# A change to a kernel

A Trainium2 kernel in Tile for eight cores. Each change is traced through the code before it is run; then its result is given, and at the end why.

## The inputs

From the reference program:

~~~python
kernel_name = 'mk_early_fusion_d1_tok_img256_r4_0d6dc0'
~~~

The reference program's inputs, by name, type and shape, before any split over the cores:

~~~text
x: bfloat16 [2, 64, 128, 64]
txt: bfloat16 [2, 128, 64]
L0_tok_W: bfloat16 [64, 1152]
L0_attn_W_qkv: bfloat16 [64, 192]
L0_attn_b_qkv: bfloat16 [192]
L0_attn_W_out: bfloat16 [64, 64]
L0_attn_b_out: bfloat16 [64]
L0_ffn_ln1_w: bfloat16 [64]
L0_ffn_ln2_w: bfloat16 [64]
L0_ffn_wq: bfloat16 [64, 64]
L0_ffn_wk: bfloat16 [32, 64]
L0_ffn_wv: bfloat16 [32, 64]
L0_ffn_wo: bfloat16 [64, 64]
L0_ffn_router_w: bfloat16 [8, 64]
L0_ffn_w1: bfloat16 [8, 170, 64]
L0_ffn_w2: bfloat16 [8, 64, 170]
L0_ffn_w3: bfloat16 [8, 170, 64]
~~~

## The kernel

This version passes the check below. Parts that the changes do not touch are left out, as marked.

~~~python
import numpy as np
import ml_dtypes
from concourse import mybir
import concourse.bass as bass
BF = mybir.dt.bfloat16
F32 = mybir.dt.float32
FR = mybir.dt.float32r
H16 = mybir.dt.float16
I32 = mybir.dt.int32
ET = mybir.EngineType
ALU = mybir.AluOpType
ACTF = mybir.ActivationFunctionType
AX = mybir.AxisListType
GROUPS = [list(range(8))]
NE, HID = 8, 170
ROUNDS = [[0, 2], [1, 3, 7], [4, 5, 6, 8]]
def input_shard_spec():
    return {}
def _width(kb):
    return 144 - 16 * kb
def _tables():
    bf = ml_dtypes.bfloat16
# ... lines 23 to 58 left out
    for i in range(8):
# ... lines 60 to 73 left out
        for k in range(128):
# ... lines 75 to 80 left out
            pc[i, k, 116] = 16 * (k // 2) + 2 * i + k % 2
    return t0, t1, t2, kpos, pc, 1 / fac
SAFE2 = 80.0 ** 2
PAIRS = [(0, 2), (4, 6), (1, 3), (5, 7)]
def kernel(tc, ins, outs):
    nc = tc.nc
    V, S, T, G, SY = nc.vector, nc.scalar, nc.tensor, nc.gpsimd, nc.sync
# ... lines 88 to 98 left out
    MAN = {ET.PE, ET.Activation, ET.DVE}
    redo, redo2 = tc.alloc_semaphore("redo"), tc.alloc_semaphore("redo2")
    with tc.sbuf_pool(name="sb", bufs=1) as sb:
        def tile(name, shape, dt=BF):
            return sb.tile(shape, dt, name=name)
# ... lines 104 to 107 left out
        SHIFT = tile("SHIFT", [128, 1], F32)
        EP38 = tile("EP38", [128, 1], F32)
        FZ = tile("FZ", [128, 512])
# ... lines 111 to 114 left out
        GS = tile("GS", [8, 512])
        MK = tile("MK", [128, 9, 128], F32)
        PC = tile("PC", [128, 120], F32)
        X = tile("X", [128, 2, 16, 64])
        XL = tile("XL", [128, 2, 64])
        TX = tile("TX", [32, 64])
        Wqkv = tile("Wqkv", [64, 192])
        Wout = tile("Wout", [64, 64])
        BQ = tile("BQ", [128, 192])
        BV = tile("BV", [64, 1])
        BO = tile("BO", [64, 1])
        LN = tile("LN", [128, 2])
        WQ3 = tile("WQ3", [128, 64])
        WO = tile("WO", [64, 64])
        RW = tile("RW", [8, 64])
        WA = tile("WA", [128, 8, 2, 64])
        WB = tile("WB", [64, 8, 2, 64])
        W2 = tile("W2", [64, 8, 192])
        WS = tile("WS", [128, 2, 64])
        HT = tile("HT", [128, 3, 128], F32)
        QC = tile("QC", [64, 2, 32])
        YNC = tile("YNC", [64, 2, 2, 128], H16)
        RK = tile("RK", [128, 3, 2, 4, 16], H16)
        RQ = tile("RQ", [128, 3, 2, 2, 4, 16], H16)
        VA = tile("VA", [128, 2, 9, 96], FR)
        ONE = tile("ONE", [128, 1])
        WOP = tile("WOP", [64, 2, 2, 32])
        OUT = tile("OUT", [128, 128])
        OUTC = tile("OUTC", [16, 128])
        PL1 = tile("PL1", [64, 2, 66])
        IDR = tile("IDR", [128, 128], FR)
        IDH = tile("IDH", [128, 128], H16)
        IDF = tile("IDF", [128, 128], F32)
        IDD = tile("IDD", [128, 64], F32)
        ZS = tile("ZS", [64, 64], FR)
        KQ = tile("KQ", [128, 2], F32)
        RHS1 = tile("RHS1", [128, 320], F32)
        RHS2 = tile("RHS2", [64, 192], F32)
        CVO = tile("CVO", [64, 1], F32)
        BQF = tile("BQF", [128, 192], F32)
        WO2 = tile("WO2", [64, 2, 64])
        RWT = tile("RWT", [64, 8], F32)
# ... lines 157 to 159 left out
        with tc.manual_schedule(engines=MAN | {ET.SP}):
# ... lines 161 to 167 left out
            W = ins["L0_tok_W"]
# ... lines 169 to 209 left out
            for nm, s in (("L0_ffn_w1", 0), ("L0_ffn_w3", 1)):
                w = ins[nm].rearrange("(j k) h c -> h j k c", k=2)
                for k in range(2):
                    sl = s if k == 0 else 1 - s
                    SY.dma_start(out=WA[:, k::2, sl, :], in_=w[0:128, :, k, :])
                    SY.dma_start(out=WB[0:42, k::2, sl, :], in_=w[128:170, :, k, :])
            G.tensor_copy(IDR[:], ident)
            G.tensor_copy(IDD[0:64, :], TB1[0:64, 0:64])
            G.tensor_copy(IDD[64:128, :], TB1[64:128, 64:128])
            G.tensor_copy(IDF[:], ident)
            G.tensor_copy(IDH[:], ident)
            G.memset(ONE[:], 1.0)
# ... lines 222 to 230 left out
            G.tensor_copy(WOP[:, :, :, 0:16], WO[:].rearrange("p (g a d) -> p a g d", a=2, g=2))
            G.tensor_copy(ZS[:], TB1[0:64, 256:320])
            pp_cm = tc.psum_pool(name="p1", bufs=1)
            pp = pp_cm.__enter__()
            def pa(shape, dt=F32, tag="a", bufs=2):
                return pp.tile(shape, dt, tag=tag, bufs=bufs, name=tag)
            wtile = [pp.tile([128, 512], F32, tag="warm", bufs=1, name="warm")]
            def warm(*cols):
                for n in cols:
                    T.matmul(wtile[0][:, 0:n], lhsT=FZ[:, 0:128], rhs=FZ[:, 0:n], start=True, stop=True, skip_group_check=True)
            warm(*[512] * 6)
            WP = pa([128, 8, 64])
            WSP = pa([128, 64])
# ... lines 244 to 249 left out
            T.matmul(WSP[64:128, 63:64], lhsT=Wl[:], rhs=Cs[0:18, 0:1], start=True, stop=True)
            warm(512, 512, 256)
            WE = tile("WE", [128, 8, 2, 64])
            S.activation(WE[:, :, 0, :], WP[:], ACTF.Copy, scale=unscale)
            V.scalar_tensor_tensor(WE[:, 0:4, 1, :], in0=WP[:, 0:4], scalar=unscale, in1=WE[:, 0:4, 0, :], op0=ALU.mult, op1=ALU.subtract)
            V.scalar_tensor_tensor(WE[:, 4:8, 1, :], in0=WP[:, 4:8], scalar=unscale, in1=WE[:, 4:8, 0, :], op0=ALU.mult, op1=ALU.subtract)
# ... lines 256 to 258 left out
            HP = [pa([128, 128]), pa([128, 128])]
            def tokens(n, p0, p1):
                for p in range(p0, p1):
                    T.matmul(HP[n][:], lhsT=WE[:, p].rearrange("q a o -> q (a o)"), rhs=X[:, :, 8 * n + p, :], start=p == 0, stop=n == 0 and p == 7)
# ... lines 263 to 275 left out
            tokens(1, 0, 8)
            T.matmul(HP[1][:], lhsT=WS[:].rearrange("q a o -> q (a o)"), rhs=XL[:], start=False, stop=True)
            S.copy(RHS1[:, 128:192], w_ps[:, 128:192])
            TXP = pa([64, 32], BF, tag="w", bufs=2)
# ... lines 280 to 284 left out
            T.matmul(w_psp[:], lhsT=Pd, rhs=Pm, start=True, stop=True)
            warm(512, 512)
            V.tensor_copy(RHS1[:, 192:256], w_ps3[:])
            V.tensor_scalar(RHS1[:, 256:320], w_psp[:], 0.125, None, op0=ALU.mult)
# ... lines 289 to 301 left out
            WQT = tile("WQT", [64, 128], F32)
            lnq = tile("lnq", [64, 1], F32)
            G.tensor_scalar(lnq[:], lnf[0:64, 0:1], 0.25, None, op0=ALU.mult)
            PS1 = [pp.tile([128, 320], F32, tag="tri", bufs=3, name="PS1") for t in range(3)]
# ... lines 306 to 312 left out
            S.activation(sqj[:], PS1[1][:, 256:320], ACTF.Square, accum_out=var[:, 1:2])
            S.activation(r1[:], var[:], ACTF.Ln, bias=EP5[:])
            S.activation(r1[:], r1[:], ACTF.Exp, scale=-0.5)
            w_ps4 = pa([64, 1], tag="w", bufs=2)
            T.matmul(w_ps4[:], lhsT=Wout[:], rhs=BV[:], start=True, stop=True)
            V.tensor_tensor(CVO[:], w_ps4[:], BO[:], op=ALU.add)
            def expert_pe(e2):
                wp = pa([128, 2, 192], BF, tag="w", bufs=2)
                for k in range(2):
                    e = 2 * e2 + k
                    T.transpose(wp[:, k, 0:128], WA[:, e].rearrange("p a c -> p (a c)"), ident)
                    T.transpose(wp[:, k, 128:192], WB[:, e].rearrange("p a c -> p (a c)"), id64)
                return wp
            def expert_copy(e2, wp):
                S.activation(W13[:, 2 * e2:2 * e2 + 2, :], wp[:], ACTF.Copy, scale=lnf[:, 1:2])
            warm(*[512] * 8)
            QKV = tile("QKV", [128, 3, 192], H16)
            S2t = tile("S2t", [128, 3, 2, 64])
# ... lines 331 to 333 left out
            BB = tile("BB", [128, 3, 64], F32)
            for t in range(3):
                S.activation(BB[:, t, :], PS1[t][:, 192:256], ACTF.Copy, scale=r1[:, t:t + 1])
            S.activation(WQT[:, 0:64].rearrange("p (a g d) -> p a g d", a=2, g=2), wt_ps[:, 0:64].rearrange("p (g a d) -> p a g d", a=2, g=2),
                         ACTF.Copy, scale=lnq[:])
            S.activation(WQT[:, 64:128], wt_ps[:, 64:128], ACTF.Copy, scale=lnf[0:64, 0:1])
            for t in range(3):
                V.scalar_tensor_tensor(S2t[:, t, 1, :], in0=QKV[:, t, 64:128], scalar=1.0, in1=QKV[:, t, 64:128], op0=ALU.mult, op1=ALU.mult, accum_out=sums[:, t, 1:2])
# ... lines 342 to 354 left out
            KV = [KVa, KVb]
            for t in range(2):
                for b in range(2):
                    sl = slice(64 * b, 64 * b + 64)
                    T.matmul(KV[b][:, 0:64], lhsT=QKV[sl, t, 128:192], rhs=K2[sl, t, :], start=t == 0, stop=False, skip_group_check=True)
            for b in range(2):
                T.matmul(KV[b][:, 0:64], lhsT=QKV[0:32, 2, 128:192], rhs=K2[0:32, 2 + b, :], start=False, stop=False, skip_group_check=True)
            for t in range(2):
                for b in range(2):
                    sl = slice(64 * b, 64 * b + 64)
                    T.matmul(KV[b][:, 64:65], lhsT=K2s[sl, t, :], rhs=ONE[sl], start=False, stop=False, skip_group_check=True)
            for b in range(2):
                T.matmul(KV[b][:, 64:65], lhsT=K2s[0:32, 2 + b, :], rhs=ONE[0:32], start=False, stop=True, skip_group_check=True)
            V.tensor_copy(PL1[:, 0, 0:65], KVa[:, 0:65])
            S.copy(PL1[:, 1, 0:65], KVb[:, 0:65])
# ... lines 370 to 378 left out
            for t in range(3):
                m = 128 if t < 2 else 32
                T.matmul(h1[t], lhsT=IDD[:], rhs=HT[:, t, 0:m], start=t < 2, stop=False, skip_group_check=True)
                T.matmul(h1[t], lhsT=BB[:, t, :], rhs=IDF[:, 0:m], start=False, stop=False, skip_group_check=True)
            for t in range(3):
                V.scalar_tensor_tensor(S2t[:, t, 0, :], in0=QKV[:, t, 0:64], scalar=1.0, in1=QKV[:, t, 0:64], op0=ALU.mult, op1=ALU.mult, accum_out=sums[:, t, 0:1])
# ... lines 385 to 388 left out
            V.tensor_scalar(den[:], sums[:, :, 0], 1e-7, 1e-12, op0=ALU.add, op1=ALU.mult)
            wp0 = expert_pe(0)
            S.activation(q4s[:], q4s[:], ACTF.Ln, bias=EP38[:])
            S.activation(q4s[:], q4s[:], ACTF.Exp, scale=0.5)
            S.copy(RHS2[:, 0:128], w_ps5[:])
            G.tensor_copy(RHS2[:, 128:192], RHS1[0:64, 256:320])
            expert_copy(0, wp0)
            V.tensor_tensor(den[:], q4s[:], den[:], op=ALU.max)
            V.reciprocal(den[:], den[:])
            Q2 = tile("Q2", [128, 3, 64])
            V.tensor_tensor(Q2[:], S2t[:, :, 0, :], den[:].unsqueeze(2).to_broadcast([128, 3, 64]), op=ALU.mult)
            QTP = pa([64, 3, 128], BF, tag="w")
# ... lines 401 to 407 left out
            for b in range(2):
                for r in range(8):
                    T.matmul(M2P[:, b, :], lhsT=EV1[:, r, 66 * b:66 * b + 64], rhs=Wout[:], start=r == 0, stop=r == 7)
            wp1 = expert_pe(1)
            ss = tile("ss", [64, 2], F32)
            EV1v = EV1[:].rearrange("p r (b f) -> p b r f", b=2)
            V.tensor_reduce(ss[:], EV1v[:, :, :, 64], axis=AX.X, op=ALU.add)
            V.tensor_scalar(ss[:], ss[:], 1e-24, 1152.0, op0=ALU.max, op1=ALU.mult)
            S.activation(ss[:], ss[:], ACTF.Ln)
            S.activation(ss[:], ss[:], ACTF.Exp, scale=-0.5)
            M2 = tile("M2", [64, 2, 64])
            V.tensor_tensor(M2[:], M2P[:], ss[:].unsqueeze(2).to_broadcast([64, 2, 64]), op=ALU.mult)
            for b in range(2):
                m2 = M2[:, b, :]
                for t in range(2):
                    T.matmul(h1[t][:, 64 * b:64 * b + 64], lhsT=m2, rhs=Q2T[:, t, 64 * b:64 * b + 64], start=False, stop=b == 1 and t == 1, skip_group_check=True)
                T.matmul(h1[2], lhsT=m2, rhs=QC[:, b, :], start=False, stop=b == 1, skip_group_check=True)
            H1T = tile("H1T", [64, 3, 128], F32)
            G.memset(H1T[:, 2, 32:128], 0.0)
            V.tensor_scalar(H1T[:, 0, :], H1P[0][:, 0:128], CVO[:, 0:1], None, op0=ALU.add)
            S.activation(H1T[:, 1, :], H1P[1][:], ACTF.Identity, bias=CVO[:, 0:1])
            V.tensor_scalar(H1T[:, 2, 0:32], H1P[0][:, 128:160], CVO[:, 0:1], None, op0=ALU.add)
            expert_copy(1, wp1)
            expert_copy(2, expert_pe(2))
            PS2 = [pp.tile([128, 192], F32, tag="tri", bufs=3, name="PS2") for t in range(3)]
            for t in range(3):
                T.matmul(PS2[t][:], lhsT=H1T[:, t, :], rhs=RHS2[:], start=True, stop=True)
            warm(*[512] * 5)
            var2 = tile("var2", [128, 3], F32)
            r2 = tile("r2", [128, 3], F32)
            sc = tile("sc", [128, 3], F32)
            for t in range(3):
                S.activation(sqj[:], PS2[t][:, 128:192], ACTF.Square, accum_out=var2[:, t:t + 1])
            S.activation(sc[:], var2[:], ACTF.Ln, bias=EP11[:], scale=1.000001)
            S.activation(sc[:], sc[:], ACTF.Exp, scale=-0.5)
            S.activation(r2[:], var2[:], ACTF.Ln, bias=EP5[:])
            S.activation(r2[:], r2[:], ACTF.Exp, scale=-0.5, bias=LN8[:])
            gx = tile("gx", [128, 3, 64], F32)
            rot = tile("rot", [128, 3, 6, 2, 2, 8], F32)
# ... lines 447 to 465 left out
            for t in range(3):
                S.activation(gx[:, t, :], PS2[t][:, 128:192], ACTF.Copy, scale=r2[:, t:t + 1])
            for b in range(1):
                wo_ps = pa([64, 2, 64], BF, tag="w", bufs=2)
# ... lines 470 to 473 left out
            T.transpose(rw_ps[:], RW[:], ident[0:8, 0:8])
            S.activation(RWT[:], rw_ps[:], ACTF.Copy, scale=lnf[0:64, 1:2])
            KTP = [pa([128, 160], H16), pa([128, 128], H16)]
            RKf = RK[:].rearrange("p t g u d -> p t (g u d)")
# ... lines 478 to 480 left out
            PL2 = tile("PL2", [128, 2, 144], H16)
            def by_query(dst, n):
                return dst[:, :, 0:128].rearrange("p b (v n) -> p n b v", n=2)[:, n]
            def by_batch(src):
                return src.rearrange("p (b v) -> p b v", b=2)
            V.tensor_copy(by_query(PL2, 0), by_batch(KTP[0][:, 0:128]))
            S.copy(by_query(PL2, 1), by_batch(KTP[1][:]))
            V.tensor_copy(PL2[:, :, 128:144], by_batch(KTP[0][:, 128:160]))
            EV2 = tile("EV2", [128, 8, 288], H16)
            with tc.collective(replica_groups=GROUPS, shared_outs=[EV2[:]], sems=1) as cc:
                (s2,) = cc.sems
                n = cc.remote_dma_broadcast_einops(EV2[:], PL2[:].rearrange("p a f -> p (a f)"), remote_sem=s2, repeat="R p f -> S p R f")
                cc.wait_inc(s2, n, acquire=[EV2[:]])
            kq2 = tile("kq2", [128, 18, 16], F32)
            n2 = tile("n2", [128, 18], F32)
            G.tensor_tensor(kq2[:, 0:6, :], kf[:].rearrange("p t g d -> p (t g) d"), kf[:].rearrange("p t g d -> p (t g) d"), op=ALU.mult)
            RQv = RQ[:].rearrange("p t a g u d -> p t (a g) u d")
            V.tensor_copy(RQv[:, :, :, 0, :], qf[:])
            S.copy(RQv[:, :, :, 1, :], qf[:])
            V.tensor_tensor(RQv[:, :, :, 2, :], qf[:], RQv[:, :, :, 0, :], op=ALU.subtract)
            V.tensor_reduce(n2[:, 0:6], kq2[:, 0:6, :], axis=AX.X, op=ALU.add)
            G.tensor_tensor(kq2[:, 6:18, :], qf[:].rearrange("p t h d -> p (t h) d"), qf[:].rearrange("p t h d -> p (t h) d"), op=ALU.mult)
            V.tensor_reduce(KQ[:, 0:1], n2[:, 0:6], axis=AX.X, op=ALU.max)
            QT = tile("QT", [128, 2, 2, 144], H16)
            warm(512, 512)
            RQf = RQ[:].rearrange("p t a g u d -> p t a (g u d)")
            QP = [pa([128, 320], H16), pa([128, 256], H16)]
            for a in range(2):
                T.transpose(QP[0][:, 128 * a:128 * a + 128], RQf[:, 0, a, :], IDH[:])
                T.transpose(QP[1][:, 128 * a:128 * a + 128], RQf[:, 1, a, :], IDH[:])
                T.transpose(QP[0][:, 256 + 32 * a:288 + 32 * a], RQf[0:32, 2, a, :], IDH[0:32, 0:32])
            for a in range(2):
                V.tensor_copy(by_query(QT[:, :, a, :], 0), by_batch(QP[0][:, 128 * a:128 * a + 128]))
                S.copy(by_query(QT[:, :, a, :], 1), by_batch(QP[1][:, 128 * a:128 * a + 128]))
                V.tensor_copy(QT[:, :, a, 128:144], by_batch(QP[0][:, 256 + 32 * a:288 + 32 * a]))
            w2q = pa([128, 4, 64], BF, tag="w", bufs=2)
            for j, (ea, eb) in enumerate(PAIRS):
                T.transpose(w2q[0:64, j, :], W2[:, ea, 128:192], id64)
                T.transpose(w2q[64:128, j, :], W2[:, eb, 128:192], id64)
            V.tensor_copy(W2B[:], w2q[:])
            w2p = pa([128, 8, 64], BF, tag="w", bufs=2)
            for e in range(8):
                T.transpose(w2p[:, e, :], W2[:, e, 0:128], id64)
            S.copy(W2A[:], w2p[:])
            expert_copy(3, expert_pe(3))
            warm(512, 512)
            EVK = tile("EVK", [128, 8], F32)
            with tc.collective(replica_groups=GROUPS, shared_outs=[EVK[:]], sems=1) as cc:
                (s4,) = cc.sems
                n = cc.remote_dma_broadcast_einops(EVK[:].unsqueeze(2), KQ[:, 0:1], remote_sem=s4, repeat="R p f -> S p R f")
                cc.wait_inc(s4, n, acquire=[EVK[:]])
            pp_cm.__exit__(None, None, None)
            pp_cm = tc.psum_pool(name="p2", bufs=1)
            pp = pp_cm.__enter__()
            G.memset(VA[:, 0].bitcast(F32), 0.0)
            G.memset(VA[:, 1].bitcast(F32), 0.0)
            G.memset(VA[:, :, :, 16:17].bitcast(F32), 1.0)
            G.memset(VA[:, :, :, 80:81].bitcast(F32), 1.0)
            G.memset(YNC[:], 0.0)
            G.dma_start(out=MK[:].rearrange("p k f -> p (k f)"), in_=kp_d[:, :].to_broadcast([128, 1152]))
            KT = tile("KT", [128, 2, 9, 128], H16)
            def kt_copy(eng, b, k0, k1):
                (eng.copy if eng is S else eng.tensor_copy)(
                    KT[:, b, k0:k1, :].rearrange("p k (r u) -> p k r u", u=16),
                    EV2[:, :, 144 * b + 16 * k0:144 * b + 16 * k1].rearrange("p r (k u) -> p k r u", u=16))
# ... lines 546 to 550 left out
            wtile[0] = pp.tile([128, 512], F32, tag="warm", bufs=1, name="warm")
            YP = [pp.tile([64, 2, 144], F32, name="YP%d" % b) for b in range(2)]
            SP_, PT, OFF = {}, {}, {}
            def scores(b, rd):
                sp = pp.tile([128, 2, 512], F32, name="sp", tag="sp", bufs=2)
                off, offs = 0, []
                for kb in ROUNDS[rd]:
                    w = _width(kb)
                    for g in range(2):
                        T.matmul(sp[:, g, off:off + 2 * w], lhsT=KT[64 * g:64 * g + 64, b, kb, :],
                                 rhs=QT[64 * g:64 * g + 64, b, :, 16 * kb:144], start=True, stop=True)
                    offs.append(off)
                    off += 2 * w
                SP_[b, rd], OFF[b, rd] = sp, (offs, off)
            def probs(b, rd):
                offs, used = OFF[b, rd]
                pt = sb.tile([128, 2, 512], FR, name="pt", tag="pt", bufs=3)
                S.activation(pt[:, :, 0:used], SP_[b, rd][:, :, 0:used], ACTF.Exp, bias=SHIFT[:])
                for kb, o in zip(ROUNDS[rd], offs):
                    blk = pt[:, :, o:o + 2 * _width(kb)].rearrange("p g (a q) -> p g a q", a=2)[:, :, :, 0:16]
                    V.tensor_tensor(blk, blk, PC[:, 98:114].unsqueeze(1).unsqueeze(1).to_broadcast([128, 2, 2, 16]), op=ALU.mult)
                PT[b, rd] = pt
            def values(b):
                vp = pp.tile([128, 9, 32], F32, name="vp", tag="m", bufs=1)
                for kb in range(9):
                    T.matmul(vp[:, kb, :], lhsT=KT[:, b, kb, :], rhs=TB1[:, 320:352], start=True, stop=True)
                V.tensor_copy(VA[:, b].rearrange("p k (g c) -> p k g c", c=16)[:, :, 0::4, :], vp[:].rearrange("p k (g c) -> p k g c", g=2))
            def outputs(b, rd):
                for kb, o in zip(ROUNDS[rd], OFF[b, rd][0]):
                    w = _width(kb)
                    for g in (1, 0):
                        T.matmul(YP[b][0:64 if g else 32, :, 16 * kb:144], lhsT=VA[:, b, kb, 32 * g:32 + 64 * g], rhs=PT[b, rd][:, g, o:o + 2 * w],
                                 start=(kb, g) == (0, 1), stop=(kb, g) == (8, 0), skip_group_check=True)
            YN = tile("YN", [64, 2, 2, 144], H16)
            YS = tile("YS", [64, 2, 2, 144], FR)
            ZR = tile("ZR", [64, 2, 2, 144], F32)
            def normalise(b):
                zpt = pp.tile([64, 2, 144], F32, name="zp", tag="m", bufs=1)
                zp = [zpt[:, 0, :], wtile[0][0:64, 0:144]]
                for a in range(2):
                    V.tensor_copy(YS[:, b, a, :], YP[b][:, a, :])
                    T.matmul(zp[a], lhsT=ZS[:], rhs=YS[:, b, a, :], start=True, stop=True)
                    S.activation(ZR[:, b, a, :], zp[a], ACTF.Ln)
                for a in range(2):
                    S.activation(ZR[:, b, a, :], ZR[:, b, a, :], ACTF.Exp, scale=-1.0)
                    V.tensor_tensor(YN[:, b, a, :], YS[:, b, a, :], ZR[:, b, a, :], op=ALU.mult)
            KQ2 = tile("KQ2", [128, 2], F32)
            kqm = tile("kqm", [1, 2], F32)
            safe = tile("safe", [1, 1], I32)
            order = [(b, rd) for b in range(2) for rd in range(3)]
            scores(*order[0])
            scores(*order[1])
            values(0)
            for k in range(6):
                probs(*order[k])
                if k + 2 < 6:
                    scores(*order[k + 2])
                if k == 1:
                    V.tensor_reduce(n2[:, 6:18], kq2[:, 6:18, :], axis=AX.X, op=ALU.add)
                    V.tensor_reduce(KQ2[:, 1:2], n2[:, 6:18], axis=AX.X, op=ALU.max)
                    V.tensor_reduce(KQ2[:, 0:1], EVK[:], axis=AX.X, op=ALU.max)
                if k == 1:
                    values(1)
                if k == 3:
                    V.tensor_reduce(kqm[:], kqt[:], axis=AX.X, op=ALU.max)
                    V.tensor_tensor(kqm[:, 0:1], kqm[:, 0:1], kqm[:, 1:2], op=ALU.mult)
                    V.tensor_scalar(safe[:], kqm[:, 0:1], SAFE2, None, op0=ALU.is_le)
                if k == 5:
                    is_safe = nc.values_load(safe[:], min_val=0, max_val=1)
                outputs(*order[k])
                if k == 5:
                    normalise(0)
                if k == 2:
                    kqt = pp.tile([1, 2, 128], F32, name="kqt", tag="m", bufs=1)
                    for u in range(2):
                        T.matmul(kqt[:, u, :], lhsT=KQ2[:, u:u + 1], rhs=IDF[:], start=True, stop=True)
            s8 = pp.tile([128, 2, 512], F32, name="s8", tag="sp", bufs=2)
            s8v = s8[:].rearrange("p a (k f) -> p (a k) f", f=128)
            s1_ = pp.tile([128, 288], F32, name="s1_", tag="m", bufs=1)
            MKC = tile("MKC", [16, 9, 128], F32)
            junk = tile("junk", [128, 8, 128], F32)
            RM = [tile("RM0", [128, 2, 4, 2], F32), tile("RMC", [16, 2, 4, 2], F32)]
            NM = [tile("NM0", [128, 2, 4], F32), tile("NMC", [16, 2, 4], F32)]
            NMT = tile("NMT", [4, 2, 144], F32)
            NB = tile("NB", [128, 2, 2, 2, 144], F32)
            ptr = tile("ptr", [128, 2, 512], FR)
            count = [0]
            def do(eng, method, *args, wait=True, **kw):
                if count[0] and wait:
                    eng.wait_ge(redo, count[0])
                getattr(eng, method)(*args, **kw).then_inc(redo, 1)
                count[0] += 1
            count2 = [0]
            def do2(eng, method, *args, wait=True, **kw):
                if count2[0] and wait:
                    eng.wait_ge(redo2, count2[0])
                getattr(eng, method)(*args, **kw).then_inc(redo2, 1)
                count2[0] += 1
            with tc.If(is_safe < 1):
                with tc.tile_critical(name="rowmax"):
# ... lines 651 to 653 left out
                    for b in range(2):
                        for g in range(2):
                            sl = slice(64 * g, 64 * g + 64)
                            for a in range(2):
                                for u, (q0, m, mk) in enumerate(((0, 128, MK), (128, 16, MKC))):
                                    for h in range(2):
                                        do(T, "matmul", s8[0:m, h, :], lhsT=QT[sl, b, a, q0:q0 + m], rhs=KT[sl, b, 4 * h:4 * h + 4, :], start=True, stop=True, wait=h == 0)
                                    do(T, "matmul", s1_[0:m, 0:128], lhsT=QT[sl, b, a, q0:q0 + m], rhs=KT[sl, b, 8, :], start=True, stop=True, wait=False)
                                    do(V, "tensor_tensor_reduce", junk[0:m], s8v[0:m], mk[0:m, 0:8, :], 1.0, -3.0e38, ALU.add, ALU.max, RM[u][:, a, 2 * b + g, 0:1])
                                    do(V, "tensor_tensor_reduce", junk[0:m, 0, :], s1_[0:m, 0:128], mk[0:m, 8, :], 1.0, -3.0e38, ALU.add, ALU.max, RM[u][:, a, 2 * b + g, 1:2])
                    s1v = s1_[0:4, :].rearrange("p (a q) -> p a q", a=2)
                    for u, (q0, m) in enumerate(((0, 128), (128, 16))):
                        do(V, "tensor_reduce", NM[u][:], RM[u][:], axis=AX.X, op=ALU.max, negate=True)
                        for a in range(2):
                            do(T, "matmul", s1v[:, a, q0:q0 + m], lhsT=NM[u][:, a, :], rhs=IDF[0:m, 0:m], start=True, stop=True)
                    do(V, "tensor_copy", NMT[:], s1v)
                    for b in range(2):
                        for g in range(2):
                            do(T, "matmul", s8[:, g, 0:288], lhsT=IDF[0:4, 2 * b + g:2 * b + g + 1].to_broadcast([4, 128]), rhs=NMT[:], start=True, stop=True)
                        do(V, "tensor_copy", NB[:, b].rearrange("p g a q -> p g (a q)"), s8[:, :, 0:288])
            with tc.If(is_safe < 1):
                with tc.tile_critical(name="redo"):
                    for b, rd in order:
                        offs, used = OFF[b, rd]
                        for k, (kb, o) in enumerate(zip(ROUNDS[rd], offs)):
                            w = _width(kb)
                            for g in range(2):
                                do2(T, "matmul", s8[:, g, o:o + 2 * w], lhsT=KT[64 * g:64 * g + 64, b, kb, :],
                                    rhs=QT[64 * g:64 * g + 64, b, :, 16 * kb:144], start=True, stop=True, wait=k == 0 and g == 0)
                        for kb, o in zip(ROUNDS[rd], offs):
                            sv = s8[:, :, o:o + 2 * _width(kb)].rearrange("p g (a q) -> p g a q", a=2)
                            do2(V, "tensor_tensor", sv, sv, NB[:, b, :, :, 16 * kb:144], op=ALU.add)
                        do2(V, "tensor_scalar", s8[:, :, 0:used], s8[:, :, 0:used], 0.0, None, op0=ALU.min)
                        do2(S, "activation", ptr[:, :, 0:used], s8[:, :, 0:used], ACTF.Exp)
                        for kb, o in zip(ROUNDS[rd], offs):
                            blk = ptr[:, :, o:o + 2 * _width(kb)].rearrange("p g (a q) -> p g a q", a=2)[:, :, :, 0:16]
                            do2(V, "tensor_tensor", blk, blk, PC[:, 98:114].unsqueeze(1).unsqueeze(1).to_broadcast([128, 2, 2, 16]), op=ALU.mult)
                        for k, (kb, o) in enumerate(zip(ROUNDS[rd], offs)):
                            w = _width(kb)
                            for g in (1, 0):
                                do2(T, "matmul", YP[b][0:64 if g else 32, :, 16 * kb:144], lhsT=VA[:, b, kb, 32 * g:32 + 64 * g], rhs=ptr[:, g, o:o + 2 * w],
                                    start=(kb, g) == (0, 1), stop=(kb, g) == (8, 0), skip_group_check=True, wait=k == 0 and g == 1)
                    s2v = s1_[0:64, :].rearrange("p (a q) -> p a q", a=2)
                    do2(V, "tensor_copy", YS[:, 0], YP[0][:])
                    do2(T, "matmul", s2v, lhsT=ZS[:], rhs=YS[:, 0], start=True, stop=True)
                    do2(S, "activation", ZR[:, 0], s2v, ACTF.Ln)
                    do2(S, "activation", ZR[:, 0], ZR[:, 0], ACTF.Exp, scale=-1.0)
                    do2(V, "tensor_tensor", YN[:, 0], YS[:, 0], ZR[:, 0], op=ALU.mult)
            normalise(1)
            for b in range(2):
                V.tensor_copy(YNC[:, b, :, 16 * b:16 * b + 16], YN[:, b, :, 128:144])
            op_ = pp.tile([128, 3, 64], F32, name="op_", tag="m", bufs=1)
            for n in range(2):
                for b in range(2):
                    for a in range(2):
                        T.matmul(op_[64 * b:64 * b + 64, n, :], lhsT=YN[:, b, a, n:128:2], rhs=WO2[:, a, :], start=a == 0, stop=a == 1, skip_group_check=True)
            for b in range(2):
                for a in range(2):
                    T.matmul(op_[:, 2, :], lhsT=YNC[:, b, a, :], rhs=WO2[:, a, :], start=(a, b) == (0, 0), stop=(a, b) == (1, 1), skip_group_check=True)
            xr = tile("xr", [128, 3, 64], F32)
            V.tensor_tensor(xr[:], op_[:], gx[:], op=ALU.add)
            pp_cm.__exit__(None, None, None)
            pp_cm = tc.psum_pool(name="p3", bufs=1)
            pp = pp_cm.__enter__()
            xrc = tile("xrc", [32, 64], FR)
            G.tensor_copy(xrc[:], xr[0:32, 2, :])
            wtile[0] = pp.tile([128, 2, 512], F32, name="hp", tag="hp", bufs=2)[:, 0, :]
            warm(512)
            sq = tile("sq", [128, 3, 64], F32)
            var3 = tile("var3", [128, 3], F32)
            for t in range(3):
                V.scalar_tensor_tensor(sq[:, t, :], in0=xr[:, t, :], scalar=1.0, in1=xr[:, t, :], op0=ALU.mult, op1=ALU.mult, accum_out=var3[:, t:t + 1])
            S.activation(var3[:], var3[:], ACTF.Ln, bias=EP6[:], scale=1.0 / 64)
            S.activation(var3[:], var3[:], ACTF.Exp, scale=-0.5)
            S.preload_act_table_set("silu_and_others")
            warm(512)
            fl = tile("fl", [128, 3, 64], F32)
            V.tensor_tensor(fl[:], xr[:], var3[:].unsqueeze(2).to_broadcast([128, 3, 64]), op=ALU.mult)
            acc = pp.tile([128, 4, 64], F32, name="acc")
            for t in range(2):
                T.matmul(acc[:, t, :], lhsT=H1T[0:64, t, :], rhs=IDF[0:64, 0:64], start=t == 0, stop=False, skip_group_check=True)
            for u in range(2):
                T.matmul(acc[0:16, 2 + u, :], lhsT=H1T[0:64, 2, u:32:2], rhs=IDF[0:64, 0:64], start=False, stop=False, skip_group_check=True)
            ftp = [pp.tile([64, 160], F32, name="ftp0", tag="a", bufs=3), pp.tile([64, 128], F32, name="ftp1", tag="a", bufs=3)]
            T.transpose(ftp[0][:, 0:128], fl[:, 0, :], IDF[:])
            T.transpose(ftp[0][:, 128:160], fl[0:32, 2, :], IDF[0:32, 0:32])
            T.transpose(ftp[1][:], fl[:, 1, :], IDF[:])
            for u in range(2):
                T.matmul(acc[0:16, 2 + u, :], lhsT=IDR[0:32, u:32:2], rhs=xrc[:], start=False, stop=False, skip_group_check=True)
            FT2 = tile("FT2", [128, 288])
            FTR = tile("FTR", [64, 3, 128], F32)
            G.memset(FTR[:, 2, :], 0.0)
            V.tensor_copy(FTR[:, 0, :], ftp[0][:, 0:128])
            V.tensor_copy(FTR[:, 2, 0:32], ftp[0][:, 128:160])
            S.copy(FT2[0:64, 128:256], ftp[1][:])
            S.copy(FT2[64:128, 128:256], ftp[1][:])
            V.tensor_copy(FTR[:, 1, :], ftp[1][:])
            for h in range(2):
                sl = slice(64 * h, 64 * h + 64)
                S.copy(FT2[sl, 0:128], ftp[0][:, 0:128])
                S.copy(FT2[sl, 256:288], ftp[0][:, 128:160])
            LP = pp.tile([128, 3, 8], F32, name="LP", tag="a", bufs=3)
            for t in (0, 2, 1):
                T.matmul(LP[:, t, :], lhsT=FTR[:, t, :], rhs=RWT[:], start=True, stop=True)
            mx = tile("mx", [128, 3, 8], F32)
            for t in range(3):
                V.max(mx[:, t, :], LP[:, t, :])
            E = tile("E", [128, 3, 8], F32)
            EM = tile("EM", [128, 3, 8], F32)
            sa = tile("sa", [128, 3], F32)
            se = tile("se", [128, 3], F32)
            V.tensor_tensor(E[:], LP[:], mx[:, :, 0:1].to_broadcast([128, 3, 8]), op=ALU.subtract)
            S.activation(E[:], E[:], ACTF.Tanh, scale=0.5)
            V.tensor_scalar(EM[:], E[:], -1.0, 1.0, op0=ALU.mult, op1=ALU.add)
            V.reciprocal(EM[:], EM[:])
            V.scalar_tensor_tensor(E[:], in0=E[:], scalar=1.0, in1=EM[:], op0=ALU.add, op1=ALU.mult)
            for t in range(3):
                V.scalar_tensor_tensor(EM[:, t, :], in0=LP[:, t, :], scalar=mx[:, t, 1:2], in1=E[:, t, :], op0=ALU.is_ge, op1=ALU.mult, accum_out=sa[:, t:t + 1])
            V.tensor_reduce(se[:], E[:], axis=AX.X, op=ALU.add)
            V.scalar_tensor_tensor(sa[:], in0=se[:], scalar=1e-9, in1=sa[:], op0=ALU.mult, op1=ALU.add)
            V.reciprocal(sa[:], sa[:])
            wg = tile("wg", [128, 3, 8])
            V.tensor_tensor(wg[:], EM[:], sa[:].unsqueeze(2).to_broadcast([128, 3, 8]), op=ALU.mult)
            chunks = [("A", e) for e in range(8)] + [("B", 0), ("B", 2), ("B", 1), ("B", 3)]
            GF = tile("GF", [128, 4, 288])
            WGT = tile("WGT", [8, 288])
            def parts_of(c):
                kind, idx = chunks[c]
                return [(idx, 0, 128)] if kind == "A" else [(PAIRS[idx][0], 0, 64), (PAIRS[idx][1], 64, 64)]
            SIL, HPS = {}, {}
            def up(c):
                hp = pp.tile([128, 2, 512], F32, name="hp", tag="hp", bufs=2)
                for u in range(2):
                    lo = 0 if chunks[c + u][0] == "A" else 128
                    for e, q0, m in parts_of(c + u):
                        bb = 0 if e % 2 == 0 else 64
                        T.matmul(hp[q0:q0 + m, u, 0:288], lhsT=W13[bb:bb + 64, e, lo:lo + m], rhs=FT2[bb:bb + 64, :], start=True, stop=True)
                sil = sb.tile([128, 2, 288], BF, name="sil", tag="sil", bufs=3)
                S.activation(sil[:], hp[:, :, 0:288], ACTF.Silu)
                SIL[c], SIL[c + 1] = sil[:, 0, :], sil[:, 1, :]
            def gate(j):
                gp = pp.tile([128, 288], F32, name="gp", tag="a", bufs=3)
                T.matmul(gp[:], lhsT=GS[:, 128 * j:128 * j + 128], rhs=WGT[:], start=True, stop=True)
                V.tensor_tensor(GF[:, j, :], FT2[:], gp[:], op=ALU.mult)
            H3, HH = {}, {}
            def lin(c):
                h3s = [pp.tile([128, 288], F32, name="h3", tag="a", bufs=3) for u in range(2)]
                jobs = [[], []]
                for u in range(2):
                    lo = 0 if chunks[c + u][0] == "A" else 128
                    for e, q0, m in parts_of(c + u):
                        bb = 64 if e % 2 == 0 else 0
                        jobs[u].append((h3s[u][q0:q0 + m, :], W13[bb:bb + 64, e, lo:lo + m], GF[bb:bb + 64, e // 2, :]))
                for pair in zip(*jobs):
                    for o, w, r in pair:
                        T.matmul(o, lhsT=w, rhs=r, start=True, stop=True)
                for u in range(2):
                    hh = sb.tile([128, 288], BF, name="hh", tag="hh", bufs=4)
                    V.tensor_tensor(hh[:], SIL[c + u], h3s[u][:], op=ALU.mult)
                    HH[c + u] = hh
            def down(c):
                kind, idx = chunks[c]
                w2 = W2A[:, idx, :] if kind == "A" else W2B[:, idx, :]
                hh = HH[c]
                for t in range(2):
                    T.matmul(acc[:, t, :], lhsT=hh[:, 128 * t:128 * t + 128], rhs=w2, start=False, stop=c == 11, skip_group_check=True)
                for u in range(2):
                    T.matmul(acc[0:16, 2 + u, :], lhsT=hh[:, 256 + u:288:2], rhs=w2, start=False, stop=c == 11, skip_group_check=True)
            up(0)
            up(2)
            wtile[0] = pp.tile([128, 512], F32, name="wt", tag="a", bufs=3)
            warm(*[512] * 3)
            wgp = pp.tile([8, 288], BF, name="wgp", tag="a", bufs=3)
            for t in range(2):
                T.transpose(wgp[:, 128 * t:128 * t + 128], wg[:, t, :], ident)
            T.transpose(wgp[:, 256:288], wg[0:32, 2, :], ident[0:32, 0:32])
            V.tensor_copy(WGT[:], wgp[:])
            gate(0)
            gate(1)
            lin(0)
            for c in range(2, 12, 2):
                if c in (2, 4):
                    gate(c // 2 + 1)
                if c + 2 < 12:
                    up(c + 2)
                lin(c)
                down(c - 2)
                down(c - 1)
            down(10)
            down(11)
            V.tensor_tensor(OUT[:], acc[:, 0:2, :].rearrange("p n c -> p (n c)"), xr[:, 0:2, :].rearrange("p n c -> p (n c)"), op=ALU.add)
            S.copy(OUTC[:], acc[0:16, 2:4, :].rearrange("p n c -> p (n c)"))
            pp_cm.__exit__(None, None, None)
            EV3 = tile("EV3", [128, 8, 128])
            EVC = tile("EVC", [16, 8, 128])
            with tc.collective(replica_groups=GROUPS, shared_outs=[EV3[:], EVC[:]], sems=1) as cc:
                (s3,) = cc.sems
# ... lines 851 to 859 left out
~~~

## The check

Each version is built for the chip and then run in the instruction-level simulator with its race detector on. The run must end, and the outputs must be finite and agree with the reference within bounds. A version can fail by a data race, a semaphore race, a deadlock, NaN or inf, wrong values, a read of memory that it has not written, or a refusal by the build. The simulator fills memory that was never written with NaN and refuses most reads of bytes that still belong to an earlier tile. Tile gives a tile its slot at its first write; tiles of one tag take their slots in the order in which the code first writes them, while other ready work may be reordered; a deadlock over slots is found when the kernel is built.

## Change 1, to the kernel above

~~~diff
--- before.py
+++ after.py
@@ -502,7 +502,6 @@
             G.tensor_tensor(kq2[:, 6:18, :], qf[:].rearrange("p t h d -> p (t h) d"), qf[:].rearrange("p t h d -> p (t h) d"), op=ALU.mult)
             V.tensor_reduce(KQ[:, 0:1], n2[:, 0:6], axis=AX.X, op=ALU.max)
             QT = tile("QT", [128, 2, 2, 144], H16)
-            warm(512, 512)
             RQf = RQ[:].rearrange("p t a g u d -> p t a (g u d)")
             QP = [pa([128, 320], H16), pa([128, 256], H16)]
             for a in range(2):
@@ -522,7 +521,6 @@
             for e in range(8):
                 T.transpose(w2p[:, e, :], W2[:, e, 0:128], id64)
             S.copy(W2A[:], w2p[:])
-            expert_copy(3, expert_pe(3))
             warm(512, 512)
             EVK = tile("EVK", [128, 8], F32)
             with tc.collective(replica_groups=GROUPS, shared_outs=[EVK[:]], sems=1) as cc:
@@ -584,15 +582,22 @@
             YN = tile("YN", [64, 2, 2, 144], H16)
             YS = tile("YS", [64, 2, 2, 144], FR)
             ZR = tile("ZR", [64, 2, 2, 144], F32)
-            def normalise(b):
+            def normalise_a(b):
+                for a in range(2):
+                    V.tensor_copy(YS[:, b, a, :], YP[b][:, a, :])
+            def normalise_b(b):
                 zpt = pp.tile([64, 2, 144], F32, name="zp", tag="m", bufs=1)
                 zp = [zpt[:, 0, :], wtile[0][0:64, 0:144]]
                 for a in range(2):
-                    V.tensor_copy(YS[:, b, a, :], YP[b][:, a, :])
                     T.matmul(zp[a], lhsT=ZS[:], rhs=YS[:, b, a, :], start=True, stop=True)
+                return zp
+            def normalise_c(b, zp):
+                for a in range(2):
                     S.activation(ZR[:, b, a, :], zp[a], ACTF.Ln)
                 for a in range(2):
                     S.activation(ZR[:, b, a, :], ZR[:, b, a, :], ACTF.Exp, scale=-1.0)
+            def normalise_d(b):
+                for a in range(2):
                     V.tensor_tensor(YN[:, b, a, :], YS[:, b, a, :], ZR[:, b, a, :], op=ALU.mult)
             KQ2 = tile("KQ2", [128, 2], F32)
             kqm = tile("kqm", [1, 2], F32)
@@ -617,9 +622,19 @@
                     V.tensor_scalar(safe[:], kqm[:, 0:1], SAFE2, None, op0=ALU.is_le)
                 if k == 5:
                     is_safe = nc.values_load(safe[:], min_val=0, max_val=1)
+                if k == 4:
+                    normalise_a(0)
+                if k == 5:
+                    normalise_c(0, zp_0)
                 outputs(*order[k])
+                if k == 4:
+                    zp_0 = normalise_b(0)
                 if k == 5:
-                    normalise(0)
+                    normalise_a(1)
+                    zp_1 = normalise_b(1)
+                    normalise_c(1, zp_1)
+                    normalise_d(0)
+                    normalise_d(1)
                 if k == 2:
                     kqt = pp.tile([1, 2, 128], F32, name="kqt", tag="m", bufs=1)
                     for u in range(2):
@@ -694,12 +709,12 @@
                                 do2(T, "matmul", YP[b][0:64 if g else 32, :, 16 * kb:144], lhsT=VA[:, b, kb, 32 * g:32 + 64 * g], rhs=ptr[:, g, o:o + 2 * w],
                                     start=(kb, g) == (0, 1), stop=(kb, g) == (8, 0), skip_group_check=True, wait=k == 0 and g == 1)
                     s2v = s1_[0:64, :].rearrange("p (a q) -> p a q", a=2)
-                    do2(V, "tensor_copy", YS[:, 0], YP[0][:])
-                    do2(T, "matmul", s2v, lhsT=ZS[:], rhs=YS[:, 0], start=True, stop=True)
-                    do2(S, "activation", ZR[:, 0], s2v, ACTF.Ln)
-                    do2(S, "activation", ZR[:, 0], ZR[:, 0], ACTF.Exp, scale=-1.0)
-                    do2(V, "tensor_tensor", YN[:, 0], YS[:, 0], ZR[:, 0], op=ALU.mult)
-            normalise(1)
+                    for b in range(2):
+                        do2(V, "tensor_copy", YS[:, b], YP[b][:])
+                        do2(T, "matmul", s2v, lhsT=ZS[:], rhs=YS[:, b], start=True, stop=True)
+                        do2(S, "activation", ZR[:, b], s2v, ACTF.Ln)
+                        do2(S, "activation", ZR[:, b], ZR[:, b], ACTF.Exp, scale=-1.0)
+                        do2(V, "tensor_tensor", YN[:, b], YS[:, b], ZR[:, b], op=ALU.mult)
             for b in range(2):
                 V.tensor_copy(YNC[:, b, :, 16 * b:16 * b + 16], YN[:, b, :, 128:144])
             op_ = pp.tile([128, 3, 64], F32, name="op_", tag="m", bufs=1)
@@ -718,7 +733,6 @@
             xrc = tile("xrc", [32, 64], FR)
             G.tensor_copy(xrc[:], xr[0:32, 2, :])
             wtile[0] = pp.tile([128, 2, 512], F32, name="hp", tag="hp", bufs=2)[:, 0, :]
-            warm(512)
             sq = tile("sq", [128, 3, 64], F32)
             var3 = tile("var3", [128, 3], F32)
             for t in range(3):
@@ -726,20 +740,15 @@
             S.activation(var3[:], var3[:], ACTF.Ln, bias=EP6[:], scale=1.0 / 64)
             S.activation(var3[:], var3[:], ACTF.Exp, scale=-0.5)
             S.preload_act_table_set("silu_and_others")
-            warm(512)
             fl = tile("fl", [128, 3, 64], F32)
             V.tensor_tensor(fl[:], xr[:], var3[:].unsqueeze(2).to_broadcast([128, 3, 64]), op=ALU.mult)
             acc = pp.tile([128, 4, 64], F32, name="acc")
             for t in range(2):
                 T.matmul(acc[:, t, :], lhsT=H1T[0:64, t, :], rhs=IDF[0:64, 0:64], start=t == 0, stop=False, skip_group_check=True)
-            for u in range(2):
-                T.matmul(acc[0:16, 2 + u, :], lhsT=H1T[0:64, 2, u:32:2], rhs=IDF[0:64, 0:64], start=False, stop=False, skip_group_check=True)
             ftp = [pp.tile([64, 160], F32, name="ftp0", tag="a", bufs=3), pp.tile([64, 128], F32, name="ftp1", tag="a", bufs=3)]
             T.transpose(ftp[0][:, 0:128], fl[:, 0, :], IDF[:])
             T.transpose(ftp[0][:, 128:160], fl[0:32, 2, :], IDF[0:32, 0:32])
             T.transpose(ftp[1][:], fl[:, 1, :], IDF[:])
-            for u in range(2):
-                T.matmul(acc[0:16, 2 + u, :], lhsT=IDR[0:32, u:32:2], rhs=xrc[:], start=False, stop=False, skip_group_check=True)
             FT2 = tile("FT2", [128, 288])
             FTR = tile("FTR", [64, 3, 128], F32)
             G.memset(FTR[:, 2, :], 0.0)
@@ -755,6 +764,10 @@
             LP = pp.tile([128, 3, 8], F32, name="LP", tag="a", bufs=3)
             for t in (0, 2, 1):
                 T.matmul(LP[:, t, :], lhsT=FTR[:, t, :], rhs=RWT[:], start=True, stop=True)
+            for u in range(2):
+                T.matmul(acc[0:16, 2 + u, :], lhsT=H1T[0:64, 2, u:32:2], rhs=IDF[0:64, 0:64], start=False, stop=False, skip_group_check=True)
+            for u in range(2):
+                T.matmul(acc[0:16, 2 + u, :], lhsT=IDR[0:32, u:32:2], rhs=xrc[:], start=False, stop=False, skip_group_check=True)
             mx = tile("mx", [128, 3, 8], F32)
             for t in range(3):
                 V.max(mx[:, t, :], LP[:, t, :])
@@ -822,14 +835,17 @@
             up(0)
             up(2)
             wtile[0] = pp.tile([128, 512], F32, name="wt", tag="a", bufs=3)
-            warm(*[512] * 3)
+            warm(*[512] * 5)
             wgp = pp.tile([8, 288], BF, name="wgp", tag="a", bufs=3)
             for t in range(2):
                 T.transpose(wgp[:, 128 * t:128 * t + 128], wg[:, t, :], ident)
             T.transpose(wgp[:, 256:288], wg[0:32, 2, :], ident[0:32, 0:32])
+            wtile[0] = pp.tile([128, 2, 512], F32, name="hp", tag="hp", bufs=2)[:, 0, :]
+            warm(512)
             V.tensor_copy(WGT[:], wgp[:])
             gate(0)
             gate(1)
+            warm(512, 512)
             lin(0)
             for c in range(2, 12, 2):
                 if c in (2, 4):
~~~

### Trace

1. The hunks, in order.
- H1 drops `warm(512, 512)` before the QP transposes: PE writes to the p1 "warm" bank.
- H2 drops `expert_copy(3, expert_pe(3))`: one p1 tag "w" tile and a write of W13[:, 6:8, :].
- H3 splits `normalise` into a, b, c, d: YS, zp (tag "m"), the warm bank, ZR, YN.
- H4 spreads the four pieces over k == 4 and k == 5, for b = 0 and b = 1.
- H5 makes the redo branch normalise both b, and removes `normalise(1)` after it.
- H6 and H7 drop two `warm(512)` in p3 and move four acc[0:16, 2+u] matmuls behind LP.
- H8 changes the warm counts (3 to 5), adds one "hp" tile as warm target, and adds 512 + 512 columns after the gates.

2. H1. The warm matmuls write only `wtile[0]`, which nothing in p1 reads, and they wait on nothing the QP transposes rely on. QP reads RQf and IDH, which the V and S copies of RQv and the G copy of IDH write. No data leaves with this hunk.

3. H2. Who else writes W13 for e = 6, 7? The writer is `S.activation(W13[:, 2 * e2:2 * e2 + 2, :], wp[:], ACTF.Copy, scale=lnf[:, 1:2])`.
- e2 = 0 (`expert_copy(0, wp0)`) writes experts 0 and 1.
- e2 = 1 (`expert_copy(1, wp1)`) writes 2 and 3.
- e2 = 2 (`expert_copy(2, expert_pe(2))`) writes 4 and 5.
- e2 = 3 was the deleted line, for 6 and 7.

No added line of the diff contains `expert_copy` or `expert_pe`. Among the printed lines W13[:, 6:8, :] now has no writer. The allocation of W13 is in a part left out.

4. Are those bytes read? `chunks` begins with ("A", 0) to ("A", 7), so c = 6 is expert 6.
- First trip, `up(0)`: chunks 0 and 1 read experts 0 and 1, written.
- Middle, `up(4)`: experts 4 and 5, written.
- In the loop at c = 4, `up(c + 2)` is `up(6)`: `parts_of(6)` gives (6, 0, 128), bb = 0, so `lhsT=W13[bb:bb + 64, e, lo:lo + m]` is W13[0:64, 6, 0:128]. For c + u = 7 it is W13[64:128, 7, 0:128].

Both ranges lie in the unwritten part. `lin(6)` reads the other halves, and the "B" chunks read lo = 128 of the same experts through PAIRS (4, 6) and (5, 7). The read is unconditional on every core. The never-written bytes hold NaN. Multiplying by a zero gate would not remove NaN.

5. Could the "w" tag chain break from the removal? The tile in question is simply absent; w2q and w2p are written and evacuated as before, and the p1 pool then closes. There is no slot cycle here.

6. H3 and H4: banks in p2. sp takes 2 × 2 banks, YP 2, "m" 1, warm 1, total 8, unchanged. Is zp_0 legal at k = 4?
- Tag "m" order: vp(0), vp(1) at k = 1, kqt at k = 2, zpt(0) at k = 4, zpt(1) at k = 5, s1_, op_.
- kqt's last reader is `V.tensor_reduce(kqm[:], kqt[:], ...)` at k = 3, earlier than `normalise_b(0)`.
- zpt(0) is read by `normalise_c(0, zp_0)` at the start of k = 5, before `normalise_b(1)` asks for the slot.

The reader of each holder stands ahead of the next writer, so the slot always comes free.

7. Does `normalise_a(0)` at k = 4 see a finished YP[0]? Order entries 0, 1, 2 are b = 0, and `outputs(0, 2)` ran at k = 2 with stop at kb = 8. Yes. `normalise_a(1)` comes after `outputs(*order[5])`, the last b = 1 group. zp[1] is the warm bank `wtile[0][0:64, 0:144]`; the b = 1 matmul overwrites it after the Ln of b = 0, an ordering Tile tracks. Each zp group is one matmul with start=True, so no partial sum is lost.

8. H5. In the branch, b = 1 reuses `s2v`. Every `do2` after the first waits for `redo2` at the full count so far, and the default wait=True holds in all ten new calls. The second matmul therefore waits for the Ln read of the first through the chain. YN[:, 1] is rewritten from the redone YP[1], which replaces the earlier `normalise_d(1)` value; if the branch is skipped, that earlier value stands. YNC and op_ read YN afterwards.

9. H6 and H7. The acc tile is 4 × 64 × 4 = 1024 bytes, one bank. Its only start is at t = 0 on acc[:, 0, :], over 128 partitions; the Trainium skill (PSUM) states that such a matmul clears the bits of the whole 2 KiB bank on the quadrants written. The moved writes to columns 128 to 255 thus still find clear bits and overwrite, then the xrc matmuls add. LP and ftp lie in other banks. xrc comes from the G copy, tracked. The moved group still precedes every `down`.

10. H8: p3 holds hp 2 × 2 banks, acc 1, "a" 3, total 8. The earlier hp tile now has no write, so it asks for no slot. The order of hp writes becomes up(0), up(2), warm, up(4). The warm tile needs up(0)'s slot, freed by its Silu, which depends on nothing later on the PE. For tag "a", gp(0) can take LP's slot, whose readers on V precede wg and hence the wgp transposes. No cycle appears.

11. Weighing. The PSUM rearrangement of H3 to H8 holds. The deletion in H2 is certain on every schedule: up(6) takes weights that no printed line writes. The first event is that read of unwritten SBUF. No earlier build fault is visible. The forecast is a failure at the read of W13[0:64, 6, 0:128], with NaN as its alternative appearance.

Verdict before the run: it reads memory that it has not written, or goes out of bounds (chance of passing: 3 in 100).

### Result

The version read memory that it had not written, or went out of bounds.

~~~text
concourse.bass_interp.WorkerFailure: Worker process crashed during simulation: 1 (exit code 1), 2 (exit code 1), 3 (exit code 1), 4 (exit code 1), 5 (exit code 1), 6 (exit code 1), 7 (exit code 1), 8 (exit code 1)
Worker 1 raised RuntimeError: Attempt to read data for sbuf tensor W13_156 (id: 59) accessed memory that's uninitialized
(The other workers' errors are in this exception's `raised`, and on stderr.)
~~~

## Trying a fix

Steps 3 and 4 found this fault. The message names sbuf tensor W13_156, uninitialized, which fits the deleted `expert_copy(3, expert_pe(3))`, the only printed writer of W13[:, 6:8, :]. A repair must supply that write before `pp_cm` closes p1; its old place keeps the tag "w" order.

~~~diff
--- before.py
+++ after.py
@@ -522,4 +522,5 @@
                 T.transpose(w2p[:, e, :], W2[:, e, 0:128], id64)
             S.copy(W2A[:], w2p[:])
+            expert_copy(3, expert_pe(3))
             warm(512, 512)
             EVK = tile("EVK", [128, 8], F32)
~~~

All eight experts then have weights in W13 before `up(6)`, `lin(6)` and the "B" chunks read them. The tag "w" tile takes the place it had in the passing kernel, so p1 needs no more banks. The remaining risk is a second fault behind the crash, in the regrouped normalisation, the redo chain or the p3 warm tile; steps 6 to 10 hold on recount, so that risk is small. Chance of passing: 92 in 100.

The patched version passed the check.

The run confirms that the restored write closes the gap; the patched version was not run on a chip. The patch cures the fault. It takes back one deletion, so the PE and ScalarE work of the fourth expert pair returns, and leaves the rest of the change in place. Another place, not run, is directly after `expert_copy(2, expert_pe(2))`, still inside p1. The try's "must supply that write before `pp_cm` closes p1" is too strict: the write has to precede `up(6)`, and its transposes need a PSUM tile, which could also be one of tag "m" in p2 (not run). No run tested the regrouped normalisation or the p3 moves alone.

## Why change 1 failed

The deciding rule, that reading memory never written is a failure, comes from the check; the missing writer comes from the code. Before the change, the e2 = 3 call stood ahead of every read of experts 6 and 7, so each half of W13 that `up` and `lin` take had been filled.

A chip would be harmed too (not run): no refusal is known there, and experts 6 and 7 would be computed from leftover SBUF bytes instead of their weights.

The trace in hindsight. The forecast was right for the right cause. Steps 3 and 4 decided it.

One false count, in step 1: the moved acc lines land in the eighth printed hunk and "H8 changes the warm counts" describes the ninth, so the diff has nine hunks, not eight. No finding depends on it. Step 8's "Every `do2` after the first waits" is also too wide: the redo matmuls of one group after its first pass wait=False. The ten new instructions do all wait. The try's "steps 6 to 10 hold on recount" is too wide by the same sentence. Step 2 leaves out the subtraction into `RQv[:, :, :, 2, :]`, which also writes what the QP transposes read; nothing turns on it. Recounted and sound: p2 and p3 at 8 banks each, the tag "m" order, four moved matmuls.

Step 3 rested partly on left-out lines, which could have held another writer; the message, with the patched version's pass, settles that none filled the gap. Steps 6, 7, 9 and 10 are supported by that pass, in the simulator only. Step 5 is borne out by the failing run, which was built and reached the read without a slot deadlock; the patched version has that tile again. Step 8 rests on the code alone, since nothing printed shows that the redo branch was taken.

To carry over. When a change deletes or moves a call that fills one slice of a tile in a series, list the slices the remaining calls write and compare them with every index the later loops read.
